# Moving the row-maximum write-back DMA from the sync queue to the GpSimd queue in the attention pipeline

A Trainium2 kernel in raw Bass, reviewed for correctness before it was run.

## The reference

~~~python
import numpy as np
import jax
import jax.numpy as jnp
def _softmax(x, axis=-1):
    return jax.nn.softmax(x, axis=axis)
def _gelu(x):
    return jax.nn.gelu(x, approximate=True)
def _silu(x):
    return jax.nn.silu(x)
def _sigmoid(x):
    return jax.nn.sigmoid(x)
def _layernorm(x, axis=-1, eps=1e-05):
    m = jnp.mean(x, axis=axis, keepdims=True)
    v = jnp.var(x, axis=axis, keepdims=True)
    return (x - m) / jnp.sqrt(v + eps)
def _scatter_add(tgt, idx, src, axis=0):
    return tgt.at[idx].add(src)
def _segment_sum(src, seg, n):
    return jax.ops.segment_sum(src, seg, n)
kernel_name = 'mk_adaln_ffn_d1_seqx_r8_f92179'
def setup_inputs(seed: int=0):
    np.random.seed(seed)
    _w = jnp.asarray
    def _rec_inputs():
        import jax
        import jax.numpy as jnp
        _rk = jax.random.key(seed)
        x = 7.22e-05 + 1 * jax.random.normal(jax.random.fold_in(_rk, 1), (16, 128, 256), jnp.float32)
        _lenS = 128 - jax.random.randint(jax.random.fold_in(_rk, 7), (16,), 0, max(1, 128 // 4) + 1, jnp.int32)
        _lenS2 = 128 - jax.random.randint(jax.random.fold_in(_rk, 8), (16,), 0, max(1, 128 // 4) + 1, jnp.int32)
        cond_2048 = jax.random.bernoulli(jax.random.fold_in(_rk, 11), 0.5063, (16, 256)).astype(jnp.float32)
        return (x, cond_2048)
    x, cond_2048 = _rec_inputs()
    def _L0_cond_setup():
        import jax, jax.numpy as jnp
        import numpy as np
        NH = 8
        NEG = -1e+30
        key = jax.random.key(seed)
        k1, k2, k3, k4 = jax.random.split(key, 4)
        B, D, T = (4, 128, 256)
        x = jax.random.normal(k1, (B, D, T), dtype=jnp.float32)
        mask = jax.random.randint(k2, (B, T), 0, 2).astype(jnp.float32)
        lim = float(np.sqrt(6.0 / (D + D)))
        Wq = jax.random.uniform(k3, (D, D), dtype=jnp.float32, minval=-lim, maxval=lim)
        Wo = jax.random.uniform(k4, (D, D), dtype=jnp.float32, minval=-lim, maxval=lim)
        return {'x': x, 'mask': mask, 'Wq': Wq, 'Wo': Wo}
    _L0_cond_all = _L0_cond_setup()
    _L0_cond_in = {k: v for k, v in _L0_cond_all.items() if k in ('Wq', 'Wo')}
    del _L0_cond_all
    def _L0_ffn_setup():
        import jax, jax.numpy as jnp
        import numpy as np
        B, S, H, I, E = (2, 256, 256, 176, 8)
        TOP_K = 2
        key = jax.random.key(seed)
        k0, k1, k2, k3, k4 = jax.random.split(key, 5)
        scale = float(np.sqrt(2.0 / (H + I)))
        return {'hidden_states': jax.random.normal(k0, (B, S, H), dtype=jnp.float32), 'router_w': jax.random.normal(k1, (E, H), dtype=jnp.float32) * H ** (-0.5), 'gate_w': jax.random.normal(k2, (E, I, H), dtype=jnp.float32) * scale, 'up_w': jax.random.normal(k3, (E, I, H), dtype=jnp.float32) * scale, 'down_w': jax.random.normal(k4, (E, H, I), dtype=jnp.float32) * scale}
    _L0_ffn_all = _L0_ffn_setup()
    _L0_ffn_in = {k: v for k, v in _L0_ffn_all.items() if k in ('router_w', 'gate_w', 'up_w', 'down_w')}
    del _L0_ffn_all
    return {'x': x, 'cond_2048': cond_2048, 'L0_cond_Wq': _L0_cond_in['Wq'], 'L0_cond_Wo': _L0_cond_in['Wo'], 'L0_ffn_router_w': _L0_ffn_in['router_w'], 'L0_ffn_gate_w': _L0_ffn_in['gate_w'], 'L0_ffn_up_w': _L0_ffn_in['up_w'], 'L0_ffn_down_w': _L0_ffn_in['down_w']}
def reference(x, cond_2048, L0_cond_Wq, L0_cond_Wo, L0_ffn_router_w, L0_ffn_gate_w, L0_ffn_up_w, L0_ffn_down_w):
    import jax
    import jax.numpy as jnp
    def _L0_cond_ref(x, mask, Wq, Wo):
        import jax, jax.numpy as jnp
        import numpy as np
        NH = 8
        NEG = -1e+30
        B, D, T = x.shape
        dk = D // NH
        scale = 1.0 / jnp.sqrt(jnp.asarray(dk, x.dtype))
        xt = jnp.transpose(x, (0, 2, 1))
        q = xt @ Wq.T
        qh = q.reshape(B, T, NH, dk).transpose(0, 2, 1, 3)
        scores = scale * jnp.einsum('bhqd,bhkd->bhqk', qh, qh)
        cmask = mask[:, None, None, :]
        rmask = mask[:, None, :, None]
        logits = (scores * cmask + (1.0 - cmask) * NEG) * rmask
        attn = jax.nn.softmax(logits, axis=-1)
        ctx = jnp.einsum('bhqk,bhkd->bhqd', attn, qh)
        ctx = ctx.transpose(0, 2, 1, 3).reshape(B, T, D)
        out = ctx @ Wo.T
        return jnp.transpose(out, (0, 2, 1))
    def _L0_ffn_ref(hidden_states, router_w, gate_w, up_w, down_w):
        import jax, jax.numpy as jnp
        import numpy as np
        B, S, H, I, E = (2, 256, 256, 176, 8)
        TOP_K = 2
        b, s, h = hidden_states.shape
        e = router_w.shape[0]
        x = hidden_states.reshape(-1, h)
        logits = jnp.einsum('th,eh->te', x, router_w)
        top_vals, top_idx = jax.lax.top_k(logits, TOP_K)
        top_w = jax.nn.softmax(top_vals, axis=-1)
        expert = top_idx[:, 0]
        weight = top_w[:, 0]
        gate = jnp.einsum('th,eih->eti', x, gate_w)
        up = jnp.einsum('th,eih->eti', x, up_w)
        act = jax.nn.silu(gate) * up
        out_e = jnp.einsum('eti,ehi->eth', act, down_w)
        combine = jax.nn.one_hot(expert, e, dtype=x.dtype) * weight[:, None]
        out = jnp.einsum('eth,te->th', out_e, combine)
        return out.reshape(b, s, h)
    x = x + _L0_ffn_ref(_L0_cond_ref(x, cond_2048, L0_cond_Wq, L0_cond_Wo), L0_ffn_router_w, L0_ffn_gate_w, L0_ffn_up_w, L0_ffn_down_w)
    return x
_drawn_inputs = setup_inputs
def setup_inputs(seed=0):
    import zlib
    import numpy as np
    out = dict(_drawn_inputs(seed))
    spreads = {}
    factors = {}
    for name, (base, spread) in spreads.items():
        noise = np.random.default_rng([zlib.crc32(name.encode()), seed]).standard_normal(out[name].shape)
        drawn = base * np.exp(spread * noise) if base else spread * noise
        out[name] = jnp.asarray(drawn.astype(out[name].dtype))
    for name, factor in factors.items():
        out[name] = (out[name] * factor).astype(out[name].dtype)
    return out
~~~

## The kernel before

This version passed the check below.

Parts that the change does not touch are left out, as marked.

~~~python
from contextlib import ExitStack
import numpy as np
import concourse.bass as bass
from concourse import mybir
F32 = mybir.dt.float32
BF16 = mybir.dt.bfloat16
I32 = mybir.dt.int32
U32 = mybir.dt.uint32
ALU = mybir.AluOpType
ACT = mybir.ActivationFunctionType
AX = mybir.AxisListType
P = 128
NEG = -1e30
NH = 8
DK = P // NH
SRING = 6
LEFT_RUNS = [(0, 0, 3), (3, 0, 2), (5, 0, 1)]
RIGHT_RUNS = [(0, 0, -3), (3, 1, -2), (5, 2, 1)]
ROWS = 6 * DK
ROW_MASK = ROWS
ROW_MAX = ROW_MASK + 1
ROWS2 = ROW_MAX + 2
STACK_DMAS = len(LEFT_RUNS) + len(RIGHT_RUNS) + 1
NSTACK = 4
NPARTS = 3
NH_ROWS = 2
LAG = 14
def adaln_ffn(nc, x, cond, wqT, wvT, woT, routerT, guT, dnT, out):
    B, D, T = x.shape
    E = routerT.shape[1]
    I2 = guT.shape[2]
    I = I2 // 2
    IR = I - P
    NT = T // P
    VC = 2 * DK
    HG = P // VC
    NG = NH // HG
    TOK = B * D
    NS = TOK // P + E - 1
    HL = T + E
    LG = P
    GATE = HL
    XROW = HL + 1
    ROW = XROW + T
    CX = P + E
    HOT = 11
    assert D == P and NT == 2 and B == 16
    ctx = ExitStack()
    with ctx:
        def sb(name, shape, dt=F32):
            return ctx.enter_context(nc.sbuf_tensor(name, shape, dt))
        def sem(name):
            return ctx.enter_context(nc.semaphore(name))
        def sems(name, n):
            return [sem(f"{name}{i}") for i in range(n)]
        bank = [ctx.enter_context(nc.psum_tensor(f"bank{i}", [P, 512], F32)) for i in range(8)]
        Q, VM, POST, PV = 5, 6, 7, 4
        parts_dram = [nc.dram_tensor(f"parts_dram{r}", [3, P, T], BF16, kind="Internal").ap() for r in range(NPARTS)]
        rows_dram = nc.dram_tensor("rows_dram", [TOK, ROW], F32, kind="Internal").ap()
# ... lines 60 to 73 left out
        wo_sb = sb("wo_sb", [P, P])
        gu_sb = sb("gu_sb", [P, NT, E, I2])
        dn_sb = sb("dn_sb", [P, E, T])
        dn2_sb = sb("dn2_sb", [IR, E, T])
        cond_sb = sb("cond_sb", [B, T])
        mask2 = sb("mask2", [B, 2, NH, T], BF16)
        cond_all = sb("cond_all", [P, B, T])
        x_sb = sb("x_sb", [P, B, T])
        q_sb = sb("q_sb", [P, 2, T])
        qm = sb("qm", [P, 2, T])
        rest = sb("rest", [P, 2, T])
        parts = sb("parts", [P, NPARTS, 3, T], BF16)
        stack = [sb(f"stack{r}", [P, 2, NH, T], BF16) for r in range(NSTACK)]
        v_sb = sb("v_sb", [P, 2, NT, NH, VC])
        row_max = sb("row_max", [P, 2, NT, NH])
        max_parts = sb("max_parts", [P, 2, NT, 2, NH], BF16)
        max_rows = sb("max_rows", [2 * NH, 2, T], BF16)
        probs = sb("probs", [P, NH, NT, T])
        pv_sb = sb("pv_sb", [P, NG, T])
        rsum = sb("rsum", [P, NT * NH])
        ctx_sb = sb("ctx_sb", [P, NT, P])
        cx_sb = sb("cx_sb", [P, HL])
        h_sb = sb("h_sb", [P, 3, XROW])
        top = sb("top", [P, 2, E])
        best = sb("best", [P, 2, E], U32)
        gap = sb("gap", [P, B])
        gap_e = sb("gap_e", [P, B])
        gap_1 = sb("gap_1", [P, B])
        onehot = sb("onehot", [P, B, E], BF16)
        earlier = sb("earlier", [P, B + 1, E], BF16)
        filled = sb("filled", [P, E, B])
        tiles = sb("tiles", [P, E])
        tiles_to = sb("tiles_to", [P, E])
        one_e = sb("one_e", [P, E])
        start = sb("start", [P, E])
        start_of = sb("start_of", [P, B, E])
        first_tile = sb("first_tile", [P, B])
        rank_of = sb("rank_of", [P, B, E])
        rank = sb("rank", [P, B])
        rank_i = sb("rank_i", [P, B], I32)
        hi_i = sb("hi_i", [P, B], I32)
        lo_i = sb("lo_i", [P, B], I32)
        rank_hi = sb("rank_hi", [P, B])
        hi = sb("hi", [P, B])
        lo = sb("lo", [P, B])
        lo_hot = sb("lo_hot", [P, B, P], BF16)
        hi_hot = sb("hi_hot", [P, B, NS], BF16)
        cols = sb("cols", [P, B, 2, NS], BF16)
        table = sb("table", [P, NS])
        token = sb("token", [P, NS])
        empty = sb("empty", [P, NS])
        take_i = sb("take_i", [P, NS], I32)
        put_i = sb("put_i", [P, NS], I32)
        expert_cmp = sb("expert_cmp", [1, NS, E])
        expert_f = sb("expert_f", [1, NS])
        expert_i = sb("expert_i", [1, NS], I32)
        got = [sb(f"got{r}", [P, ROW]) for r in range(SRING)]
        gotT = sb("gotT", [P, 2, NT, P])
        silu = sb("silu", [P, 2, I])
        act_sb = sb("act_sb", [P, 2, I])
        actT = sb("actT", [P, 2, NT, P])
        y_sb = [sb(f"y_sb{r}", [P, T]) for r in range(SRING)]
        consts_made = sem("consts_made")
        iotas_made = sem("iotas_made")
        rows_made = sem("rows_made")
        values_made = sem("values_made")
        turn_made = sem("turn_made")
        cond_in = sem("cond_in")
        CHUNKS = [(0, 1), (1, 2), (2, 4), (4, 8), (8, 16)]
        chunk_of = [i for i, (lo_, hi_) in enumerate(CHUNKS) for _ in range(lo_, hi_)]
        cond_all_in = sems("cond_all_in", len(CHUNKS))
        x_in = sems("x_in", len(CHUNKS))
        wq_in = sem("wq_in")
        wv_in = sem("wv_in")
        wo_in = sem("wo_in")
        router_in = sem("router_in")
        experts_in = sem("experts_in")
        mask_made = sem("mask_made")
        x_out = sem("x_out")
        q_done = sem("q_done")
        q_copied = sem("q_copied")
        qm_made = sem("qm_made")
        part0_made = sem("part0_made")
        rest_made = sem("rest_made")
        parts_made = sem("parts_made")
        first_masked = sem("first_masked")
        first_hi = sem("first_hi")
        first_rest = sem("first_rest")
        first_parts = sem("first_parts")
        parts_out = sems("parts_out", NPARTS)
        stack_in = sems("stack_in", NSTACK)
        mask_in = sems("mask_in", NSTACK)
        v_done = sem("v_done")
        v_copied = sem("v_copied")
        s1_done = sem("s1_done")
        max_done = sem("max_done")
        max_hi_made = sem("max_hi_made")
        max_lo_made = sem("max_lo_made")
        max_turned = sem("max_turned")
        max_copied = sem("max_copied")
        max_in = sems("max_in", 2)
        s2_done = sem("s2_done")
        exp_done = sem("exp_done")
        pv_done = sem("pv_done")
        pv_copied = sem("pv_copied")
        pvT_done = sem("pvT_done")
        recip_done = sem("recip_done")
        norm_done = sem("norm_done")
        cx_done = sem("cx_done")
        cx_copied = sem("cx_copied")
        h_done = sem("h_done")
        h_copied = sem("h_copied")
        h_out = sems("h_out", 3)
        top_made = sem("top_made")
        gap_made = sem("gap_made")
        best_made = sem("best_made")
        onehot_made = sem("onehot_made")
        gap_exp = sem("gap_exp")
        gap_added = sem("gap_added")
        gate_made = sem("gate_made")
        added = sem("added")
        route_step = sem("route_step")
        ranks_done = sem("ranks_done")
        cols_made = sem("cols_made")
        lo_made = sem("lo_made")
        lo_hot_made = sem("lo_hot_made")
        rest_hot_made = sem("rest_hot_made")
        table_done = sem("table_done")
        take_made = sem("take_made")
        put_made = sem("put_made")
        experts_found = sem("experts_found")
        got_in = sems("got_in", SRING)
        g_turned = sem("g_turned")
        g_copied = sem("g_copied")
        gu_done = sem("gu_done")
        silu_done = sem("silu_done")
        act_done = sem("act_done")
        a_turned = sem("a_turned")
        a_copied = sem("a_copied")
        dn_done = sem("dn_done")
        y_done = sem("y_done")
        y_out = sems("y_out", SRING)
        N_EXPERT_DMAS = 14
        STEPS = B + 4
        def lagged(s, h):
            n = s * NH + h - LAG
            return (n // NH, n % NH) if 0 <= n < B * NH else None
        def there(b):
            return 0 <= b < B
        block = ctx.enter_context(nc.Block())
        @block.gpsimd
        def _(pool):
            g = nc.gpsimd
            g.memset(ident[:, :], 0.0).then_inc(consts_made, 1)
            pool.wait_ge(consts_made, 1)
            g.affine_select(out=ident[:, :], in_=ident[:, :], compare_op=ALU.not_equal, fill=1.0, base=0,
                            pattern=[[-1, P]], channel_multiplier=1).then_inc(consts_made, 1)
            g.memset(v_sb[:, :, :, :, :], 0.0).then_inc(values_made, 1)
            pool.wait_ge(values_made, 1)
            g.memset(v_sb[:, :, :, :, DK:DK + 1], 1.0).then_inc(values_made, 1)
            pool.wait_ge(consts_made, 2)
            g.tensor_copy(ident_b[:, :], ident[:, :]).then_inc(consts_made, 1)
            g.tensor_copy(turn_rt[:, 0, 0:P], ident[:, :]).then_inc(turn_made, 1)
            g.tensor_copy(turn_rt[:, 1, E:CX], ident[:, :]).then_inc(turn_made, 1)
            def make_parts(b):
                k, r = b % 2, b % NPARTS
                pool.wait_ge(q_copied, b)
                pool.wait_ge(cond_all_in[chunk_of[b]], 16)
                if b == 2:
                    pool.wait_ge(first_parts, 2)
                g.tensor_tensor(qm[:, k, :], q_sb[:, k, :], cond_all[:, b, :], ALU.mult).then_inc(qm_made, 1)
                pool.wait_ge(qm_made, b)
                if b >= NPARTS:
                    pool.wait_ge(parts_out[r], 16 * (b // NPARTS))
                g.tensor_copy(parts[:, r, 0, :], qm[:, k, :]).then_inc(part0_made, 1)
                pool.wait_ge(part0_made, b)
                g.tensor_tensor(rest[:, k, :], qm[:, k, :], parts[:, r, 0, :], ALU.subtract).then_inc(rest_made, 1)
                g.tensor_tensor(parts[:, r, 1, :], qm[:, k, :], parts[:, r, 0, :], ALU.subtract).then_inc(parts_made, 1)
                pool.wait_ge(rest_made, b)
                pool.wait_ge(parts_made, 2 * b - 1)
                g.tensor_tensor(parts[:, r, 2, :], rest[:, k, :], parts[:, r, 1, :], ALU.subtract).then_inc(parts_made, 1)
            def split_max(b):
                k = b % 2
                pool.wait_ge(max_done, NH * (b + 1))
                if b >= 2:
                    pool.wait_ge(max_turned, b - 1)
                g.tensor_copy(max_parts[:, k, :, 0, :], row_max[:, k, :, :]).then_inc(max_hi_made, 1)
                pool.wait_ge(max_hi_made, b + 1)
                g.tensor_tensor(max_parts[:, k, :, 1, :], row_max[:, k, :, :], max_parts[:, k, :, 0, :],
                                ALU.subtract).then_inc(max_lo_made, 1)
            def add_tokens(b):
                pool.wait_ge(onehot_made, b + 1)
                if b > 0:
                    pool.wait_ge(added, b)
                g.tensor_tensor(earlier[:, b + 1, :], earlier[:, b, :], onehot[:, b, :], ALU.add).then_inc(added, 1)
            def add_gap(b):
                pool.wait_ge(gap_exp, b + 1)
                g.tensor_scalar(gap_1[:, b:b + 1], gap_e[:, b:b + 1], 1.0, None, ALU.add).then_inc(gap_added, 1)
            def iota(ap, pattern, base=0, per_partition=0):
                g.iota(ap, pattern, base=base, channel_multiplier=per_partition,
                       allow_small_or_imprecise_dtypes=True).then_inc(iotas_made, 1)
            make_parts(1)
            g.memset(one_e[:, :], 1.0).then_inc(iotas_made, 1)
            g.memset(earlier[:, 0, :], 0.0).then_inc(iotas_made, 1)
            iota(iota_e[:, :], [[1, E]])
            for s in range(STEPS):
                if there(s - 1):
                    split_max(s - 1)
                if there(s - 4):
                    add_tokens(s - 4)
                    add_gap(s - 4)
                if there(s + 2):
                    make_parts(s + 2)
                if s == 1:
                    g.memset(before[:, :], 1.0).then_inc(consts_made, 1)
                    g.memset(ones_b[:, :], 1.0).then_inc(consts_made, 1)
                    pool.wait_ge(consts_made, 5)
                    g.affine_select(out=before[:, :], in_=before[:, :], compare_op=ALU.is_gt, fill=0.0, base=0,
                                    pattern=[[1, P]], channel_multiplier=-1).then_inc(consts_made, 1)
                    iota(iota_col[:, :], [[1, P]])
                if s == 2:
                    iota(iota_p[:, :, :], [[0, B], [0, NS]], 0, 1)
                if s == 3:
                    iota(iota_b[:, :, :], [[1, B], [0, NS]], 1)
                if s == 4:
                    iota(iota_s[:, :, :], [[0, B], [1, NS]])
                if s == 5:
                    iota(fill[:, :, :], [[0, E], [P, B]])
                    iota(tile_e[:, :, :], [[1, NS], [0, E]])
                    pool.wait_ge(iotas_made, 9)
            pool.wait_ge(lo_made, 1)
            for b in range(HOT, B):
                g.tensor_scalar(lo_hot[:, b, :], iota_col[:, :], lo[:, b:b + 1], None, ALU.is_equal).then_inc(rest_hot_made, 1)
            for k in range(3):
                pool.wait_ge(h_out[k], 16 * len(range(k, B, 3)))
            pool.wait_ge(x_out, 16 * B)
            pool.wait_ge(take_made, 1)
            out_rows = out.rearrange("b d t -> (b d) t")
            for n in range(NS + SRING):
                c, m = n % SRING, n - SRING
                if m >= 0:
                    pool.wait_ge(y_done, m + 1)
                    if m == 0:
                        pool.wait_ge(put_made, 1)
                    g.indirect_dma_start(out_rows, bass.IndirectOffsetOnAxis(ap=put_i[:, m:m + 1], axis=0),
                                         y_sb[c][:, :], None, bounds_check=TOK - 1,
                                         oob_is_err=False).then_inc(y_out[c], 16)
                if n < NS:
                    g.indirect_dma_start(got[c][:, :], None, rows_dram[:, :],
                                         bass.IndirectOffsetOnAxis(ap=take_i[:, n:n + 1], axis=0)).then_inc(got_in[c], 16)
            for c in range(SRING):
                pool.wait_ge(y_out[c], 16 * len(range(c, NS, SRING)))
        def load_x(eng, i):
            a, z = CHUNKS[i]
            eng.dma_start(x_sb[:, a:z, :], x[a:z, :, :].rearrange("a p t -> p a t")).then_inc(x_in[i], 16)
        def load_cond(eng, i):
            a, z = CHUNKS[i]
            eng.dma_start(cond_all[:, a:z, :].rearrange("p a t -> p (a t)"),
                          cond[a:z, :].rearrange("(o a) t -> o (a t)", o=1).to_broadcast([P, (z - a) * T])).then_inc(cond_all_in[i], 16)
        def read_run(eng, b, side, run):
            row, p, n = run
            src = parts_dram[b % NPARTS][p:p + max(n, 1)].rearrange("p (k h) t -> p k (h t)", h=NH)
            if n > 0:
                src = src.rearrange("p k w -> (p k) w")
            else:
                src = src.to_broadcast([-n, DK, NH * T])
            eng.dma_start(stack[b % NSTACK][row * DK:(row + abs(n)) * DK, side, :, :].rearrange("r h t -> r (h t)"),
                          src).then_inc(stack_in[b % NSTACK], 16)
        @block.sync
        def _(sp):
            def write_parts(b):
                r = b % NPARTS
                if b == 0:
                    sp.wait_ge(first_parts, 2)
                else:
                    sp.wait_ge(parts_made, 2 * b)
                sp.dma_start(parts_dram[r].rearrange("p r t -> r p t"), parts[:, r, :, :]).then_inc(parts_out[r], 16)
            def read_mask(b):
                k = b % NSTACK
                if b == 0:
                    sp.wait_ge(mask_made, 2)
                    sp.wait_ge(rows_made, NSTACK)
                sp.dma_start(stack[k][ROW_MASK:ROW_MASK + 1, :, :, :], mask2[b:b + 1, :, :, :]).then_inc(mask_in[k], 16)
            def read_parts(b):
                k = b % NSTACK
                sp.wait_ge(parts_out[b % NPARTS], 16 * (b // NPARTS + 1))
                if b >= NSTACK:
                    sp.wait_ge(s2_done, NH * (b - NSTACK + 1))
                for side, runs in enumerate((LEFT_RUNS, RIGHT_RUNS)):
                    for run in runs:
                        read_run(sp, b, side, run)
            def write_max(b):
                k = b % 2
                sp.wait_ge(max_copied, b + 1)
                sp.dma_start(stack[b % NSTACK][ROW_MAX:ROW_MAX + 2, 1, :, :], max_rows[:, k, :]).then_inc(max_in[k], 16)
            def write_row(b):
                sp.wait_ge(gate_made, b + 1)
                sp.dma_start(rows_dram[b * P:(b + 1) * P, 0:XROW], h_sb[:, b % 3, :]).then_inc(h_out[b % 3], 16)
            def write_x(b):
                sp.wait_ge(x_in[chunk_of[b]], 16)
                sp.dma_start(rows_dram[b * P:(b + 1) * P, XROW:ROW], x_sb[:, b, :]).then_inc(x_out, 16)
            def load_experts(i):
                if i < 8:
                    k, e = i // 4, i % 4 * 2
                    sp.dma_start(gu_sb[:, k, e:e + 2, :],
                                 guT[e:e + 2, k * P:(k + 1) * P, :].rearrange("e p i -> p e i")).then_inc(experts_in, 16)
                elif i < 12:
                    e = (i - 8) * 2
                    sp.dma_start(dn_sb[:, e:e + 2, :], dnT[e:e + 2, 0:P, :].rearrange("e i t -> i e t")).then_inc(experts_in, 16)
                else:
                    e = (i - 12) * 4
                    sp.dma_start(dn2_sb[:, e:e + 4, :], dnT[e:e + 4, P:I, :].rearrange("e i t -> i e t")).then_inc(experts_in, 16)
            load_x(sp, 0)
            sp.dma_start(wq_sb[:, :], wqT).then_inc(wq_in, 16)
            load_x(sp, 1)
            sp.dma_start(wv_sb[:, :], wvT).then_inc(wv_in, 16)
            write_parts(0)
            sp.wait_ge(parts_out[0], 16)
            for run in LEFT_RUNS:
                read_run(sp, 0, 0, run)
            load_x(sp, 2)
            read_mask(0)
            write_parts(1)
            sp.dma_start(wo_sb[:, :], woT).then_inc(wo_in, 16)
            sp.dma_start(turn_rt[:, 0, P:CX], routerT[0:P, :]).then_inc(router_in, 16)
            sp.dma_start(turn_rt[:, 1, 0:E], routerT[P:2 * P, :]).then_inc(router_in, 16)
            for s in range(STEPS):
                if there(s + 1):
                    read_parts(s + 1)
                    read_mask(s + 1)
                if there(s - 1):
                    write_max(s - 1)
                if s == 0:
                    load_x(sp, 3)
                    load_cond(sp, 3)
                if s == 2:
                    load_x(sp, 4)
                    load_cond(sp, 4)
                if there(s - 4):
                    write_row(s - 4)
                if s >= 3 and there(s - 3):
                    write_x(s - 3)
                if there(s + 2):
                    write_parts(s + 2)
                if 0 <= s - 2 < N_EXPERT_DMAS:
                    load_experts(s - 2)
            for b in range(STEPS - 3, B):
                write_x(b)
        @block.tensor
        def _(pe):
            t_ = nc.tensor
            def project_q(b):
                pe.wait_ge(x_in[chunk_of[b]], 16)
                if b == 0:
                    pe.wait_ge(wq_in, 16)
                elif b == 1:
                    pe.wait_ge(first_masked, 1)
                else:
                    pe.wait_ge(q_copied, b - 1)
                t_.matmul(bank[Q][:, 0:T], wq_sb[:, :], x_sb[:, b, :], start=True, stop=True).then_inc(q_done, 1)
            def project_v(b):
                if b == 0:
                    pe.wait_ge(wv_in, 16)
                else:
                    pe.wait_ge(max_copied, b)
                for k in range(NT):
                    mm = t_.matmul(bank[VM][:, T + k * P:T + (k + 1) * P], x_sb[:, b, k * P:(k + 1) * P], wv_sb[:, :],
                                   start=True, stop=True)
                mm.then_inc(v_done, 1)
            def turn_max(b):
                pe.wait_ge(max_lo_made, b + 1)
                pe.wait_ge(v_copied, b + 1)
                if b == 0:
                    pe.wait_ge(consts_made, 3)
                to = bank[VM][:, :].bitcast(BF16)
                for q in range(NT):
                    mm = t_.transpose(to[0:2 * NH, q * P:(q + 1) * P],
                                      max_parts[:, b % 2, q, :, :].rearrange("p a h -> p (a h)"), ident_b[:, :])
                mm.then_inc(max_turned, 1)
            def scores_for_max(b, h):
                k, n = b % NSTACK, NH * b + h
                if h == 0:
                    pe.wait_ge(stack_in[k], 16 * 6 * (b // NSTACK + 1))
                if n >= 2:
                    pe.wait_ge(max_done, n - 1)
                for q in range(NT):
                    mm = t_.matmul(bank[h % 2][:, q * T:(q + 1) * T], stack[k][0:ROWS, 0, h, q * P:(q + 1) * P],
                                   stack[k][0:ROWS, 1, h, :], start=True, stop=True)
                mm.then_inc(s1_done, 1)
            def scores_for_exp(b, h):
                k, n = b % NSTACK, NH * b + h
                if h == 0:
                    pe.wait_ge(max_in[b % 2], 16 * (b // 2 + 1))
                    pe.wait_ge(mask_in[k], 16 * (b // NSTACK + 1))
                if n >= 2:
                    pe.wait_ge(exp_done, n - 1)
                for q in range(NT):
                    mm = t_.matmul(bank[2 + h % 2][:, q * T:(q + 1) * T], stack[k][0:ROWS2, 0, h, q * P:(q + 1) * P],
                                   stack[k][0:ROWS2, 1, h, :], start=True, stop=True)
                mm.then_inc(s2_done, 1)
            def apply_probs(b, g, k):
                if k == 0:
                    pe.wait_ge(exp_done, NH * b + HG * (g + 1))
                    if g == 0:
                        pe.wait_ge(v_copied, b + 1)
                        if b > 0:
                            pe.wait_ge(pv_copied, b)
                for c in range(HG):
                    mm = t_.matmul(bank[PV][c * VC:(c + 1) * VC, g * T:(g + 1) * T], v_sb[:, b % 2, k, HG * g + c, :],
                                   probs[:, HG * g + c, k, :], start=(k == 0), stop=(k == NT - 1))
                if k == NT - 1:
                    mm.then_inc(pv_done, 1)
            def turn_products(b):
                pe.wait_ge(pv_copied, b + 1)
                if b > 0:
                    pe.wait_ge(h_copied, b)
                for q in range(NT):
                    for g in range(NG):
                        mm = t_.transpose(bank[POST][:, (q * NG + g) * P:(q * NG + g + 1) * P],
                                          pv_sb[:, g, q * P:(q + 1) * P], ident[:, :])
                mm.then_inc(pvT_done, 1)
            def turn_context(b):
                pe.wait_ge(norm_done, b + 1)
                if b == 0:
                    pe.wait_ge(router_in, 32)
                    pe.wait_ge(turn_made, 2)
                for k in range(NT):
                    mm = t_.matmul(bank[POST][:, k * P:k * P + CX], ctx_sb[:, k, :], turn_rt[:, k, :],
                                   start=(k == 0), stop=(k == NT - 1), skip_group_check=True)
                mm.then_inc(cx_done, 1)
            def project_out(b):
                pe.wait_ge(cx_copied, b + 1)
                if b == 0:
                    pe.wait_ge(wo_in, 16)
                t_.matmul(bank[POST][:, 0:HL], wo_sb[:, :], cx_sb[:, :], start=True, stop=True).then_inc(h_done, 1)
            project_q(0)
            project_q(1)
            for s in range(STEPS):
                for h in range(NH):
                    if there(s):
                        scores_for_max(s, h)
                    second = lagged(s, h)
                    if second:
                        scores_for_exp(*second)
                    if h == 0:
                        if there(s + 2):
                            project_q(s + 2)
                        if there(s - 1):
                            project_v(s - 1)
                    if h == 1 and there(s - 3):
                        turn_products(s - 3)
                    if h == 2 and there(s - 1):
                        turn_max(s - 1)
                    if h in (2, 3) and there(s - 2):
                        apply_probs(s - 2, 0, h - 2)
                    if h == 4 and there(s - 3):
                        turn_context(s - 3)
                    if h == 5 and there(s - 3):
                        project_out(s - 3)
                    if h in (6, 7) and there(s - 2):
                        apply_probs(s - 2, 1, h - 6)
            pe.wait_ge(added, B)
            pe.wait_ge(consts_made, 6)
            t_.matmul(bank[0][:, 0:B * E], before[:, :], onehot[:, :, :].rearrange("p b e -> p (b e)"), start=True, stop=False)
            t_.matmul(bank[0][:, 0:B * E], ones_b[:, :], earlier[:, 0:B, :].rearrange("p b e -> p (b e)"), start=False, stop=True)
            t_.matmul(bank[1][:, 0:E], ones_b[:, :], earlier[:, B, :], start=True, stop=True).then_inc(ranks_done, 1)
            pe.wait_ge(cols_made, 1)
            order = list(range(HOT, B)) + list(range(HOT))
            pe.wait_ge(rest_hot_made, B - HOT)
            for b in order:
                if b < HOT:
                    pe.wait_ge(lo_hot_made, b + 1)
                mm = t_.matmul(bank[2][:, 0:2 * NS], lo_hot[:, b, :], cols[:, b, :, :].rearrange("p a s -> p (a s)"),
                               start=(b == order[0]), stop=(b == order[-1]))
            mm.then_inc(table_done, 1)
            pe.wait_ge(experts_found, 1)
            pe.wait_ge(experts_in, 16 * N_EXPERT_DMAS)
            def expert_of(n):
                return pe.value_load(expert_i[0:1, n:n + 1], min_val=0, max_val=E - 1)
            def turn_got(n):
                c = n % SRING
                pe.wait_ge(got_in[c], 16 * (n // SRING + 1))
                if n > 0:
                    pe.wait_ge(g_copied, n)
                for k in range(NT):
                    at = k * (P + E)
                    mm = t_.transpose(bank[0][:, k * P:(k + 1) * P], got[c][:, at:at + P], ident[:, :])
                mm.then_inc(g_turned, 1)
            def gate_up(n, e):
                m2 = n % 2
                pe.wait_ge(g_copied, n + 1)
                if n >= 2:
                    pe.wait_ge(act_done, n - 1)
                for k in range(NT):
                    mm = t_.matmul(bank[1 + m2][:, 0:I2], gotT[:, m2, k, :],
                                   gu_sb[:, k, bass.ds(e, 1), :].rearrange("p a i -> p (a i)"),
                                   start=(k == 0), stop=(k == NT - 1))
                mm.then_inc(gu_done, 1)
            def turn_act(n):
                m2 = n % 2
                pe.wait_ge(act_done, n + 1)
                if n > 0:
                    pe.wait_ge(a_copied, n)
                t_.transpose(bank[3][:, 0:P], act_sb[:, m2, 0:P], ident[:, :])
                t_.transpose(bank[3][0:IR, P:2 * P], act_sb[:, m2, P:I], ident[:, :]).then_inc(a_turned, 1)
            def down(n, e):
                m2 = n % 2
                pe.wait_ge(a_copied, n + 1)
                if n >= 2:
                    pe.wait_ge(y_done, n - 1)
                t_.matmul(bank[4 + m2][:, 0:T], actT[:, m2, 0, :],
                          dn_sb[:, bass.ds(e, 1), :].rearrange("p a t -> p (a t)"), start=True, stop=False)
                t_.matmul(bank[4 + m2][:, 0:T], actT[0:IR, m2, 1, :],
                          dn2_sb[:, bass.ds(e, 1), :].rearrange("p a t -> p (a t)"),
                          start=False, stop=True).then_inc(dn_done, 1)
            for n in range(NS + 3):
                if n >= 1 and n - 1 < NS:
                    e_up = expert_of(n - 1)
                if n >= 3:
                    e_down = expert_of(n - 3)
                if n < NS:
                    turn_got(n)
# ... lines 596 to 602 left out
        def _(act):
# ... lines 604 to 649 left out
            for s in range(STEPS):
                for h in range(NH):
# ... lines 652 to 654 left out
                    if h == 0:
                        if there(s - 3):
                            copy_products(s - 3)
                        if there(s + 2):
                            copy_q(s + 2)
                    if h == 1 and there(s - 1):
                        copy_v(s - 1)
                    if h == 4 and there(s - 3):
                        copy_context(s - 3)
                    if h == 5 and there(s - 3):
                        copy_hidden(s - 3)
                    if h == 7 and there(s - 3):
                        exp_gap(s - 3)
            act.wait_ge(gap_exp, B)
# ... lines 669 to 689 left out
        def _(dve):
            v = nc.vector
            minus_pair = float(np.frombuffer(np.array([0xBF80BF80], np.uint32).tobytes(), np.float32)[0])
            def minus_rows(k):
                v.memset(stack[k][ROW_MASK:P, 0, :, :].rearrange("p h t -> p (h t)").bitcast(F32), minus_pair).then_inc(rows_made, 1)
            minus_rows(0)
            dve.wait_ge(q_done, 1)
# ... lines 697 to 705 left out
            v.tensor_tensor(parts[:, 0, 2, :], rest[:, 0, :], parts[:, 0, 1, :], ALU.subtract).then_inc(first_parts, 1)
            for k in range(1, NSTACK):
                minus_rows(k)
            dve.wait_ge(cond_in, 16)
# ... lines 710 to 718 left out
            def copy_max(b):
                dve.wait_ge(max_turned, b + 1)
                if b >= 2:
                    dve.wait_ge(max_in[b % 2], 16 * (b // 2))
                v.tensor_copy(max_rows[:, b % 2, :], bank[VM][:, :].bitcast(BF16)[0:2 * NH, 0:T]).then_inc(max_copied, 1)
            def normalize(b):
                dve.wait_ge(pvT_done, b + 1)
# ... lines 726 to 751 left out
            for s in range(STEPS):
                for h in range(NH):
                    if there(s):
                        reduce_max(s, h)
                    if h == 1 and there(s - 4):
                        make_gate(s - 4)
                    if h == 2:
                        if there(s - 3):
                            normalize(s - 3)
                        if there(s - 1):
                            copy_max(s - 1)
                    if h == 6 and there(s - 3):
                        find_top(s - 3)
                    if h == 7 and there(s - 3):
                        find_best(s - 3)
                        mark_best(s - 3)
# ... lines 768 to 845 left out
def kernel(x, cond_2048, L0_cond_Wq, L0_cond_Wo, L0_ffn_router_w, L0_ffn_gate_w, L0_ffn_up_w, L0_ffn_down_w):
# ... lines 847 to 859 left out
    for name, a in data.items():
        a = np.ascontiguousarray(a)
        arrays[f"in_{name}"] = a
        args.append(nc.dram_tensor(f"in_{name}", a.shape, mb.dt.from_np(a.dtype), kind="ExternalInput").ap())
    args.append(nc.dram_tensor("out_0", x.shape, mb.dt.from_np(x.dtype), kind="ExternalOutput").ap())
# ... lines 865 to 868 left out
~~~

## The change

The change takes `write_max`, the small DMA that puts the transposed row maxima into rows `ROW_MAX` and `ROW_MAX + 1` of the score stack, off the sync queue, which already issues the part, mask, row and weight transfers. GpSimd now issues it straight after `split_max` for the same batch, so the split of the maxima and their write-back sit together. The waits, addresses and semaphores stay as they were, and only the issuing engine changes.

~~~diff
--- before.py
+++ after.py
@@ -260,8 +260,12 @@
                 g.tensor_copy(max_parts[:, k, :, 0, :], row_max[:, k, :, :]).then_inc(max_hi_made, 1)
                 pool.wait_ge(max_hi_made, b + 1)
                 g.tensor_tensor(max_parts[:, k, :, 1, :], row_max[:, k, :, :], max_parts[:, k, :, 0, :],
                                 ALU.subtract).then_inc(max_lo_made, 1)
+            def write_max(b):
+                k = b % 2
+                pool.wait_ge(max_copied, b + 1)
+                g.dma_start(stack[b % NSTACK][ROW_MAX:ROW_MAX + 2, 1, :, :], max_rows[:, k, :]).then_inc(max_in[k], 16)
             def add_tokens(b):
                 pool.wait_ge(onehot_made, b + 1)
                 if b > 0:
                     pool.wait_ge(added, b)
@@ -278,8 +282,9 @@
             iota(iota_e[:, :], [[1, E]])
             for s in range(STEPS):
                 if there(s - 1):
                     split_max(s - 1)
+                    write_max(s - 1)
                 if there(s - 4):
                     add_tokens(s - 4)
                     add_gap(s - 4)
                 if there(s + 2):
@@ -361,12 +366,8 @@
                     sp.wait_ge(s2_done, NH * (b - NSTACK + 1))
                 for side, runs in enumerate((LEFT_RUNS, RIGHT_RUNS)):
                     for run in runs:
                         read_run(sp, b, side, run)
-            def write_max(b):
-                k = b % 2
-                sp.wait_ge(max_copied, b + 1)
-                sp.dma_start(stack[b % NSTACK][ROW_MAX:ROW_MAX + 2, 1, :, :], max_rows[:, k, :]).then_inc(max_in[k], 16)
             def write_row(b):
                 sp.wait_ge(gate_made, b + 1)
                 sp.dma_start(rows_dram[b * P:(b + 1) * P, 0:XROW], h_sb[:, b % 3, :]).then_inc(h_out[b % 3], 16)
             def write_x(b):
@@ -400,10 +401,8 @@
             for s in range(STEPS):
                 if there(s + 1):
                     read_parts(s + 1)
                     read_mask(s + 1)
-                if there(s - 1):
-                    write_max(s - 1)
                 if s == 0:
                     load_x(sp, 3)
                     load_cond(sp, 3)
                 if s == 2:
~~~

## The check

The check is the build for the chip, then a run in the instruction-level simulator with its race detector on. The run must end, and the outputs must be finite and agree with the reference within bounds. The ways it can end:

A. it passes
B. a data race: two accesses to the same memory (SBUF, PSUM or DRAM) that nothing orders, a PSUM bank conflict among them
C. a semaphore race: a wait that different increments can meet, or an increment or clear that is not ordered with a wait and can change what the wait sees
D. deadlock or hang: instructions wait on each other for ever, whether the build finds the cycle, the simulator stops, or the run times out
E. NaN or inf turns up in an output or on the way
F. wrong values: finite, but they differ from the reference by more than the check allows
G. a read of memory that was never written or still holds another tile's data, or an access out of bounds
H. the build refuses the kernel: no space, an operand or instruction that the hardware rules do not allow, or a check of the builder such as low-precision accumulation
I. the chip stops the program with an error

## The review, before the run

**Data and layout of the moved DMA.** Source and destination are both BF16, so no cast is involved. The access patterns are identical to those the sync queue used: 16 partitions of `max_rows[:, k, :]` into `[2, NH, T]` at partitions 97 and 98. Side 1 of those rows is disjoint from `minus_rows`, which fills side 0 only, and from the mask row 96. Safe.

**Source reuse.** `copy_max(b)` for b >= 2 waits `max_in[b % 2] >= 16 * (b // 2)`. The write of batch b-2 has therefore landed before `max_rows` is overwritten, and each `max_in[k]` has one DMA in flight at a time. PE waits `16 * (b // 2 + 1)`. The counts are unchanged. Safe.

**Destination reuse.** On sync, `read_parts` had waited for `s2_done` of batch b-4 before `write_max(b)`. Pool has no such direct wait. However, `max_copied >= b + 1` follows `max_turned`, which follows PE's `turn_max(b)` in step b+1. By then PE has issued the exp scores of batch b-4 long before, and matmuls complete in order. Ordered transitively.

**Sync queue after the removal.** `write_row`, `write_x` and `write_parts` keep their own waits, and none needed `max_copied`. Safe.

**Program order on Pool.** This deserves the least trust, because Pool now blocks in the middle of its step. In step s it runs `split_max(s-1)`, then `write_max(s-1)`, then `add_tokens(s-4)`, `add_gap(s-4)` and `make_parts(s+2)`. The new `pool.wait_ge(max_copied, b + 1)` with b = s-1 needs DVE's `copy_max(s-1)`, which DVE reaches at step s, h == 2. Everything DVE does earlier in step s must be independent of the Pool work that follows `write_max` in step s.

Steps 1 to 3:
- PE's `turn_max(s-1)` at h == 2 needs `max_lo_made` (Pool, already issued) and `v_copied` (ACT, h == 1).
- PE's scores for batch s use parts from `make_parts(s)`, which Pool made in step s-2, or before the loop for batch 1.
- The lagged exp scores at h = 0..5 belong to batch s-2, whose `write_max` was in Pool's previous step.
- `there(s-4)` is false, so DVE has no `make_gate`. These steps go through.

Step 4:
- Pool runs `split_max(3)` after `max_done >= 32`, then stops in `write_max(3)` on `max_copied >= 4`. The count is 3, from batches 0, 1 and 2.
- DVE runs `reduce_max(4, 0)` and `reduce_max(4, 1)`, then `if h == 1 and there(s - 4): make_gate(s - 4)`, that is `make_gate(0)`. `copy_max(3)` comes only at h == 2.
- The body of `make_gate` is not shown. Its input is `gap_1`, which Pool's `add_gap` writes with `.then_inc(gap_added, 1)`, and no shown code waits on `gap_added`. The earlier version passed the race detector, so `make_gate(0)` must wait for Pool's `add_gap(0)`, in effect `gap_added >= 1`.
- `add_gap(0)` stands after `write_max(3)` in Pool's stream, so `gap_added` is still 0.

The cycle closes: Pool waits for DVE's `copy_max(3)`; DVE sits before it in `make_gate(0)`; that waits for Pool's `add_gap(0)`, which is behind the blocked wait. PE does complete `turn_max(3)`, so `max_turned` is 4, but DVE cannot consume it. PE then stops at `scores_for_max(4, 4)`, which needs `max_done >= 35` while it stands at 34.

Before the change, sync held the `max_copied` wait, and Pool went directly from `split_max(3)` to `add_tokens(0)` and `add_gap(0)`. Placing `write_max` after `add_gap` would remove this cycle.

**Other failures first?** Numerics are untouched. No read of unwritten memory appears before step 4, since `max_in` still gates the exp scores. No unordered access was found in batches 0 to 3. The remaining doubt is the hidden body of `make_gate`.

Chances: A 3%, B 1%, C 1%, D 93%, E 0%, F 0.5%, G 0.5%, H 1%, I 0%.

Forecast: D

## The result

The version deadlocked.

~~~text
DeadlockException: Deadlock detected!
simulate(): machine quiescent with 40 timeline(s) still parked — deadlock:
  core 0 I-1191: parked on DeviceAcquire { device: Engine { engine: PE, component: WAIT_STAGE }, role: OTHER, parts: DeviceParts { mask: 65535, mode: 0 } }
  core 0 I-1191: parked on SemWait { wait: SyncWait { sync_type: semaphore, id: 147, ant_name: Some("max_done"), wait_mode: sem_ge_imm, wait_value: Some(35), wait_reg: None }, receive_overhead_ns: 29 }
  core 0 I-1192: parked on DeviceAcquire { device: Engine { engine: PE, component: WAIT_STAGE }, role: OTHER, parts: DeviceParts { mask: 65535, mode: 0 } }
  core 0 I-1194: parked on DeviceAcquire { device: Engine { engine: PE, component: WAIT_STAGE }, role: OTHER, parts: DeviceParts { mask: 65535, mode: 0 } }
  core 0 I-1195: parked on DeviceAcquire { device: Engine { engine: PE, component: WAIT_STAGE }, role: OTHER, parts: DeviceParts { mask: 65535, mode: 0 } }
  core 0 I-1197: parked on DeviceAcquire { device: Engine { engine: PE, component: WAIT_STAGE }, role: OTHER, parts: DeviceParts { mask: 65535, mode: 0 } }
  core 0 I-1198: parked on DeviceAcquire { device: Engine { engine: PE, component: WAIT_STAGE }, role: OTHER, parts: DeviceParts { mask: 65535, mode: 0 } }
  core 0 I-1200: parked on DeviceAcquire { device: Engine { engine: PE, component: WAIT_STAGE }, role: OTHER, parts: DeviceParts { mask: 65535, mode: 0 } }
  core 0 I-1201: parked on DeviceAcquire { device: Engine { engine: PE, component: WAIT_STAGE }, role: OTHER, parts: DeviceParts { mask: 65535, mode: 0 } }
  core 0 I-158: parked on SemWait { wait: SyncWait { sync_type: semaphore, id: 151, ant_name: Some("max_copied"), wait_mode: sem_ge_imm, wait_value: Some(4), wait_reg: None }, receive_overhead_ns: 8 }
  core 0 I-3729: parked on SemWait { wait: SyncWait { sync_type: semaphore, id: 154, ant_name: Some("s2_done"), wait_mode: sem_ge_imm, wait_value: Some(23), wait_reg: None }, receive_overhead_ns: 8 }
  core 0 I-3731: parked on DeviceAcquire { device: Engine { engine: Activation, component: WAIT_STAG
~~~

## The repair

A later version passed the same check. Against the failing version:

~~~diff
--- before.py
+++ after.py
@@ -275,24 +275,24 @@
                 g.tensor_scalar(gap_1[:, b:b + 1], gap_e[:, b:b + 1], 1.0, None, ALU.add).then_inc(gap_added, 1)
             def iota(ap, pattern, base=0, per_partition=0):
                 g.iota(ap, pattern, base=base, channel_multiplier=per_partition,
                        allow_small_or_imprecise_dtypes=True).then_inc(iotas_made, 1)
             make_parts(1)
             g.memset(one_e[:, :], 1.0).then_inc(iotas_made, 1)
             g.memset(earlier[:, 0, :], 0.0).then_inc(iotas_made, 1)
             iota(iota_e[:, :], [[1, E]])
             for s in range(STEPS):
+                if there(s - 4):
+                    add_tokens(s - 4)
+                    add_gap(s - 4)
                 if there(s - 1):
                     split_max(s - 1)
                     write_max(s - 1)
-                if there(s - 4):
-                    add_tokens(s - 4)
-                    add_gap(s - 4)
                 if there(s + 2):
                     make_parts(s + 2)
                 if s == 1:
                     g.memset(before[:, :], 1.0).then_inc(consts_made, 1)
                     g.memset(ones_b[:, :], 1.0).then_inc(consts_made, 1)
                     pool.wait_ge(consts_made, 5)
                     g.affine_select(out=before[:, :], in_=before[:, :], compare_op=ALU.is_gt, fill=0.0, base=0,
                                     pattern=[[1, P]], channel_multiplier=-1).then_inc(consts_made, 1)
                     iota(iota_col[:, :], [[1, P]])
~~~

## Which parts matter

Each of these was run through the same check:

- only the part of the repair at lines 284 to 284 (from `if there(s - 1):`) of the failing version: failed with a data race ("RaceCondition: Single-core race (core 0) / READ(gap_1) without proper synchronization with prior op WRITE(gap_1) which is Pool instruction #70, but this READ is only synchronized with Pool instructions through #62. / Prior Instruction I-184 :  PL TensorScalarPtr wait:S[gap_exp]>=2 out=[dt.float32@gap_1_set+1:[[16, 128], [1, 1]]] in=[dt.float32@gap_e_set+1:[[16, 128], [1, 1]], 1] op0=AluOpType.add reverse0=False op1=AluOpType.bypass reverse1=False apply_transpose=False is_tensor_scalar_addr=False is_scalar_tensor_tensor=False is_tensor_tensor_scan=False n")
- only the part of the repair at lines 287 to 289 (from `if there(s - 4):`) of the failing version: deadlocked, as before

## Why

The fault is the placement of `write_max(s - 1)` in GpSimd's step. It now stands directly after `split_max(s - 1)` and ahead of `add_tokens(s - 4)` and `add_gap(s - 4)`. Its `pool.wait_ge(max_copied, b + 1)` holds GpSimd's whole in-order stream.

Code order in step 4:
- **GpSimd:** `split_max(3)`, the wait for `max_copied >= 4`, then `add_tokens(0)` and `add_gap(0)`.
- **VectorE:** `reduce_max(4, 0)`, `reduce_max(4, 1)`, `make_gate(0)` at `h == 1`, `reduce_max(4, 2)`, then `normalize(1)` and `copy_max(3)` at `h == 2`.

GpSimd waits for `copy_max(3)`, which VectorE has behind `make_gate(0)`. `make_gate(0)` waits for the write of `gap_1` by `add_gap(0)`, which GpSimd has behind its own wait. Steps 1 to 3 pass because `there(s - 4)` is false in them.

The message fits these numbers:
- I-158 waits for `max_copied` 4, which is `write_max` with b = 3.
- I-1191 on PE waits for `max_done` 35. This is `scores_for_max(4, 4)`: n = 36, and the wait is n - 1. PE already passed the wait for 34 at n = 35, so `max_done` is exactly 34. VectorE has therefore finished `reduce_max(4, 1)` and not `reduce_max(4, 2)`. In the shown loop only `make_gate(0)` lies between them.
- PE stopped after `h == 3`, so `turn_max(3)` is behind it and is not what VectorE lacks.
- The last exp scores PE issued are n = 32 + 3 - 14 = 21, which is 22 increments of `s2_done`. The wait for 23 is a consequence of the stop.

The repair moves `add_tokens(s - 4)` and `add_gap(s - 4)` ahead of `split_max(s - 1)` and `write_max(s - 1)`. GpSimd then releases `make_gate(0)` before it waits on VectorE's `copy_max(3)`. `add_gap(0)` itself needs only `gap_exp >= 1`, from ScalarE at step 3, `h == 7`. No wait was weakened, so this is a cure, and the full check passed.

The repair has two halves, and both are needed:
- **Insertion alone** leaves both copies, so `gap_added` rises twice per batch. The second `add_gap(0)` brings it to 2 before `gap_1[:, 1]` is written. The race names the write with `gap_exp` >= 2, which is `add_gap(1)`, as Pool #70, with the read ordered only through #62. The first `add_gap(1)` is the eighth instruction after the second `add_gap(0)`: five in `make_parts(6)`, one iota, `add_tokens(1)` and `add_gap(1)`. That matches if waits are not counted. It also shows that the run got past the step-4 stop.
- **Deletion alone** removes every `add_gap`, so the producer never runs and the kernel deadlocks.

The DMA's addresses and counts, and the removal from the sync queue, have nothing to do with the fault. The passing version keeps all of them.

Moving only `add_gap` ahead of `write_max`, or moving only `write_max` to after `add_gap`, should also break this cycle; neither was run. The body of `make_gate` is left out and the tool text is cut before any VectorE line, so its exact wait is inferred from `max_done` and from the `gap_1` race.

## On a chip

It would hang on a chip too: the cycle lies in the program order and the semaphore waits of two engines, and no timing resolves it. The Trainium skill's "Debugging Trainium Hangs" gives unsatisfiable semaphore waits as a cause of kernel hangs, and "DMA: Bandwidth & Descriptors" says that a DMA's wait is held on the issuing sequencer, so the later GpSimd work cannot pass it. No run on a chip is shown.

## The review in hindsight

The forecast and the cause were right. The deciding step was listing both engines' work in step 4 in code order: `make_gate(0)` at `h == 1` stands before `copy_max(3)` at `h == 2`, while `add_gap(0)` stands behind the new wait.

The review also filled the gap left by the missing `make_gate` body soundly. `make_gate` reads `gap_1`, which Pool's `add_gap` writes with an increment of `gap_added` that has no visible waiter, and the earlier version had passed the race detector, so a hidden wait that orders this read after the write had to exist. The later race on `gap_1` supports that.

Its prediction that PE stops at `scores_for_max(4, 4)`, needing 35 with 34 present, agrees with the tool message. Its cure, `write_max` after `add_gap`, is an order that the repair also gives; moving `write_max` alone was not run. No real flaw appears.

## What to carry to other kernels

When a DMA moves to another engine's queue, its waits move too and hold everything behind them in that stream. List what the new queue issues after the wait, and check whether the engine that must satisfy the wait needs any of it first. Do this at the first trip where every lagged stage is active, since here three steps pass before the cycle closes at step 4. When work is reordered to repair this, move it rather than copy it: a second copy of an increment let a counted wait pass early and gave a data race.
